# A change to a kernel

A Trainium2 kernel in raw Bass. Each change is traced through the code before it is run; then its result is given, and at the end why.

## The inputs

From the reference program:

~~~python
kernel_name = 'mk_vit_tower_d1_tok_img1024_r4_3a5fec'
~~~

The reference program's inputs, by name, type and shape:

~~~text
x: float32 [32, 3, 96, 96]
L0_tok_W_lin: float32 [256, 768]
L0_tok_b_lin: float32 [256]
L0_tok_class_token: float32 [1, 1, 256]
L0_tok_position_embeddings: float32 [1, 37, 256]
L0_attn_Wq: float32 [256, 256]
L0_attn_Wk: float32 [256, 256]
L0_attn_Wv: float32 [256, 256]
L0_attn_Wc: float32 [256, 256]
L0_ffn_w1: float32 [1024, 256]
L0_ffn_conv_w: float32 [1024, 1, 3]
L0_ffn_conv_b: float32 [1024]
L0_ffn_w2: float32 [256, 1024]
~~~

## The kernel

This version passes the check below. Parts that the changes do not touch are left out, as marked.

~~~python
import concourse.bass as bass
from concourse import mybir
from contextlib import ExitStack
def vit_tower(nc: bass.Bass, x, w_lin, b_lin, cls, pos, wq, wk, wv, wc, w1, conv_w, conv_b, w2, out):
    fp32 = mybir.dt.float32
    fp32r = mybir.dt.float32r
    bf16 = mybir.dt.bfloat16
    ALU = mybir.AluOpType
    ACT = mybir.ActivationFunctionType
    AX = mybir.AxisListType
    P = 128
    B, C, H, W = x.shape
    D, F = w_lin.shape
    HID = w1.shape[0]
    PS = 16
    HP, WP = H // PS, W // PS
    L = HP * WP + 1
    KF = F // P
    KD = D // P
    KH = HID // P
    HB = 16
    NHALF = B // HB
    GI = 8
    G = B // GI
    T = GI * L
    TI = P // L
    TILES = [(i * L, min(TI, GI - i) * L) for i in range(0, GI, TI)]
    NT = len(TILES)
    R = TI * L
    EPS_LN, EPS_K, EPS_Q = 1e-5, 1e-6, 1e-5
    ROUND = 1.5 * 2.0 ** 23
    QMAX = 127.0
    BANK = 512
    NPAIR = 4
    def step_uses(g):
        use = []
        if g < G:
            use += [("hnT", g), ("k", g)]
        if g >= 2:
            use += [("scale", g - 2)]
        if g < G:
            use += [("v", g), ("q", g)]
        if g == 0:
            use += [("x", 1, k) for k in range(KF)] + [("w1T",)]
        if 1 <= g <= G:
            use += [("xqT", g - 1)]
        if g + 1 < G:
            use += [("emb01", g + 1)]
        if g >= 2:
            use += [("f2_01", g - 2), ("f2_2", g - 2)]
        if 1 <= g <= G:
            use += [("f1", g - 1, 0), ("f1", g - 1, 1)]
        if g + 1 < G:
            use += [("emb2", g + 1)]
        if 1 <= g <= G:
            use += [("f1", g - 1, 2)]
        if g < G:
            use += [("wc01", g), ("wc2", g)]
        if g == 0:
            use += [("w2T",)]
        if 1 <= g <= G:
            use += [("f1", g - 1, 3)]
        return use
    ring = [("lin", 0), ("lin", 1)] + [("x", 0, k) for k in range(KF)] + [("emb01", 0), ("emb2", 0), ("wsum",)]
    ring += [u for g in range(G + 2) for u in step_uses(g)]
    pair_of = {key: n % NPAIR for n, key in enumerate(ring)}
    before = {key: ring[n - NPAIR] for n, key in enumerate(ring) if n >= NPAIR}
    with ExitStack() as ctx:
        def sb(name, shape, dt=fp32):
            return ctx.enter_context(nc.sbuf_tensor(name, shape, dt))
        def sem(name):
            return ctx.enter_context(nc.semaphore(name))
        x_sb = sb("x_sb", [HB * HP, C, PS * W])
        x_r = sb("x_r", [HB * HP, C, WP, PS * PS])
# ... lines 75 to 78 left out
        w2q = sb("w2q", [P, KD, HID], bf16)
        w1T = sb("w1T", [P, KD, KH, P], fp32r)
        w2T = sb("w2T", [P, KH, D], bf16)
        cw_sb = sb("cw_sb", [P, KH, 3])
# ... lines 83 to 87 left out
        ones = sb("ones", [P, P])
        image_start = sb("image_start", [P, KD * T])
        minus_half = sb("minus_half", [P, NT])
        wabs = sb("wabs", [P, 2])
        wmean = sb("wmean", [P, 2])
        wscale = sb("wscale", [P, 2])
        wstep = sb("wstep", [P, 2])
# ... lines 95 to 103 left out
        hnT = sb("hnT", [P, KD, T])
        k_sb = sb("k_sb", [P, KD, T])
        kv_sb = sb("kv_sb", [P, KD, T])
        ksum = sb("ksum", [P, KD, T])
        kvsum = sb("kvsum", [P, KD, T])
        krec = sb("krec", [P, KD, T])
# ... lines 110 to 114 left out
        var2 = sb("var2", [R, NT])
        rstd2 = sb("rstd2", [R, NT])
        cen = sb("cen", [R, NT, D])
        cmax = sb("cmax", [R, NT])
        amax1 = sb("amax1", [R, NT])
        step1 = sb("step1", [R, NT])
        inv1 = sb("inv1", [R, NT])
        fac1 = sb("fac1", [R, NT])
        qr = sb("qr", [R, NT, D])
        xq = sb("xq", [R, NT, D])
# ... lines 125 to 127 left out
        act_h = sb("act_h", [P, KH, T])
# ... lines 129 to 134 left out
        s_row = sb("s_row", [P, T])
        z = sb("z", [P, KH, T])
        w1_sb = z[:, :, :].rearrange("p k t -> p (k t)")[:, :KH * D]
        w2_sb = y[:, :, :].rearrange("p k t -> p (k t)")[:, :KD * HID]
        q2 = sb("q2", [P, KH, T], bf16)
        pairs = [ctx.enter_context(nc.psum_tensor(f"pair{i}", [P, 2, BANK], fp32)) for i in range(NPAIR)]
        def pair(key):
            return pairs[pair_of[key]]
        x_in = [[sem(f"x_in{h}_{c}") for c in range(C)] for h in range(NHALF)]
        lin_in, attn_w_in, wc_in, w1_in, w2_in, conv_in = (sem(n) for n in (
            "lin_in", "attn_w_in", "wc_in", "w1_in", "w2_in", "conv_in"))
# ... lines 146 to 150 left out
        w1r_d, w2r_d, w1q_ok, w2q_ok, w1T_ps, w1T_ok, w2T_ps, w2T_ok = (sem(n) for n in (
            "w1r_d", "w2r_d", "w1q_ok", "w2q_ok", "w1T_ps", "w1T_ok", "w2T_ps", "w2T_ok"))
        x_ps, emb_ps, hnT_ps, k_ps, v_ps, q_ps, wc_ps, xqT_ps, f1_ps, max_ps, row_ps, f2_ps = (sem(n) for n in (
            "x_ps", "emb_ps", "hnT_ps", "k_ps", "v_ps", "q_ps", "wc_ps", "xqT_ps", "f1_ps", "max_ps", "row_ps",
            "f2_ps"))
        patches_ok, xT_ok, h1_ok, st1_ok, mv1_ok, var1_ok, rstd1_ok, hn_ok, hnT_ok = (sem(n) for n in (
            "patches_ok", "xT_ok", "h1_ok", "st1_ok", "mv1_ok", "var1_ok", "rstd1_ok", "hn_ok", "hnT_ok"))
        k_ok, kv_ok, keps_ok, ksum_ok, kvsum_ok, krec_ok, mix_ok, tq_ok, o_ok = (sem(n) for n in (
            "k_ok", "kv_ok", "keps_ok", "ksum_ok", "kvsum_ok", "krec_ok", "mix_ok", "tq_ok", "o_ok"))
        h2_ok, st2_ok, mv2_ok, var2_ok, rstd2_ok, cen_ok, cmax_ok, am1_ok, amc1_ok, inv1_ok, fac1_ok = (
            sem(n) for n in ("h2_ok", "st2_ok", "mv2_ok", "var2_ok", "rstd2_ok", "cen_ok", "cmax_ok", "am1_ok",
                             "amc1_ok", "inv1_ok", "fac1_ok"))
        qr_ok, xq_ok, hi_ok, lo_ok = (sem(n) for n in ("qr_ok", "xq_ok", "hi_ok", "lo_ok"))
        tap1_ok, tap0_ok, conv_ok, silu_ok, hmax_ok, am2_ok, amc2_ok, inv2_ok, step2_ok, rep_ok, row_ok = (
            sem(n) for n in ("tap1_ok", "tap0_ok", "conv_ok", "silu_ok", "hmax_ok", "am2_ok", "amc2_ok", "inv2_ok",
                             "step2_ok", "rep_ok", "row_ok"))
        z_ok, q2_ok, out_ok, mv_init = sem("z_ok"), sem("q2_ok"), sem("out_ok"), sem("mv_init")
        def emptied(key):
            what, n = key[0], (key[1] if len(key) > 1 else 0)
            return {
                "lin": (lin_ok, n + 1), "x": (xT_ok, n * KF + key[-1] + 1 if what == "x" else 0),
# ... lines 172 to 175 left out
                "f1": (conv_ok, n * (KH // 2) + key[-1] + 1 if what == "f1" else 0), "scale": (row_ok, n + 1),
                "f2_01": (out_ok, n * NT + 2), "f2_2": (out_ok, n * NT + NT),
            }[what]
        x_v = x.rearrange("b c (hp p) w -> c b hp (p w)", p=PS)
        xT_v = xT[:, :, :].rearrange("p k (b l) -> p k b l", l=L)
        out_v = out.rearrange("b l d -> (b l) d")
        block = ctx.enter_context(nc.Block())
# ... lines 183 to 212 left out
        def _(pool):
# ... lines 214 to 218 left out
            pool.wait_ge(ident_ok, 1)
            nc.gpsimd.tensor_copy(ident_b[:, :], ident[:, :]).then_inc(identb_ok, 1)
            nc.gpsimd.memset(ones[:, :], 1.0).then_inc(ones_ok, 1)
            nc.gpsimd.memset(minus_half[:, :], -0.5).then_inc(small_ok, 1)
            nc.gpsimd.memset(image_start[:, :], 1.0).then_inc(start_z, 1)
            pool.wait_ge(start_z, 1)
            nc.gpsimd.memset(image_start[:, :].rearrange("p (i l) -> p i l", l=L)[:, :, 0], 0.0).then_inc(start_ok, 1)
# ... lines 226 to 229 left out
            def inv_root(var, rstd, var_ok, rstd_ok, g):
                pool.wait_ge(var_ok, g + 1)
                nc.gpsimd.tensor_tensor(rstd[:, :], var[:, :], minus_half[:R, :], ALU.pow).then_inc(rstd_ok, 1)
            def scale_hidden(f):
                pool.wait_ge(row_ok, f + 1)
                for i in range(KH // 2):
                    if f >= 1:
                        pool.wait_ge(q2_ok, 4 * (f - 1) + i + 1)
                    nc.gpsimd.tensor_tensor(z[:, 2 * i:2 * i + 2, :], act_h[:, 2 * i:2 * i + 2, :],
                                            s_row[:, :].unsqueeze(1).to_broadcast([P, 2, T]),
                                            ALU.mult).then_inc(z_ok, 1)
# ... lines 241 to 246 left out
                                        ALU.add).then_inc(r_d, 1)
                pool.wait_ge(r_d, 1)
                nc.gpsimd.tensor_scalar(w_sb[:, :], w_sb[:, :], -ROUND, 1.0, ALU.add, ALU.mult).then_inc(r_d, 1)
            for g in range(G + 2):
                if 1 <= g <= G:
                    inv_root(var2, rstd2, var2_ok, rstd2_ok, g - 1)
                if g >= 2:
                    scale_hidden(g - 2)
                if g + 1 < G:
                    inv_root(var1, rstd1, var1_ok, rstd1_ok, g + 1)
        @block.tensor
        def _(pe):
            def take(key):
                if key in before:
                    pe.wait_ge(*emptied(before[key]))
                return pair(key)
# ... lines 263 to 273 left out
            def transpose_x(half):
                for k in range(KF):
                    c, f0 = k // 2, (k % 2) * P
                    pe.wait_ge(patches_ok, half * C + c + 1)
                    ps = take(("x", half, k))
                    n = HB * HP
                    for wp in range(WP):
                        at = (wp % 3) * n
                        last = nc.tensor.transpose(ps[:, wp // 3, at:at + n], x_r[:, c, wp, f0:f0 + P], ident[:n, :n])
                    last.then_inc(x_ps, 1)
            def embed(g, j):
                t0, n = TILES[j]
                pe.wait_ge(xT_ok, KF * (g * GI // HB + 1))
                ps = take(("emb01" if j == 0 else "emb2", g)) if j != 1 else pair(("emb01", g))
                for k in range(KF):
                    last = nc.tensor.matmul(ps[:n, j % 2, :D], xT[:, k, g * T + t0:g * T + t0 + n], linT[:, k, :],
                                            start=(k == 0), stop=(k == KF - 1))
                last.then_inc(emb_ps, 1)
            def to_channels(g, key, src, src_ok, signal):
                ps = take((key, g))
                for j, (t0, n) in enumerate(TILES):
                    pe.wait_ge(src_ok, g * NT + j + 1)
                    for d in range(KD):
                        last = nc.tensor.transpose(ps[:, d, t0:t0 + n], src[:n, j, d * P:(d + 1) * P], ident[:n, :n])
                last.then_inc(signal, 1)
            def project(g, key, w_sb, signal):
                ps = take((key, g))
                pe.wait_ge(hnT_ok, g + 1)
                for e in range(KD):
                    for d in range(KD):
                        last = nc.tensor.matmul(ps[:, e, :T], w_sb[:, d, e * P:(e + 1) * P], hnT[:, d, :],
                                                start=(d == 0), stop=(d == KD - 1))
                last.then_inc(signal, 1)
# ... lines 307 to 315 left out
            def ffn_up(f, i):
                if i == 0:
                    pe.wait_ge(lo_ok, f + 1)
                    pe.wait_ge(w1T_ok, 1)
                ps = take(("f1", f, i))
                for b in range(2):
                    n = 0
                    for part in (xq_hi, xq_lo):
                        for d in range(KD):
                            last = nc.tensor.matmul(ps[:, b, :T], w1T[:, d, 2 * i + b, :], part[:, d, :],
                                                    start=(n == 0), stop=(n == 2 * KD - 1))
                            n += 1
                last.then_inc(f1_ps, 1)
# ... lines 329 to 340 left out
            def ffn_down(f):
                pe.wait_ge(q2_ok, KH // 2 * (f + 1))
                pe.wait_ge(w2T_ok, 1)
                for j, (t0, n) in enumerate(TILES):
                    if j != 1:
                        ps = take(("f2_01" if j == 0 else "f2_2", f))
                    for k in range(KH):
                        last = nc.tensor.matmul(ps[:n, j % 2, :D], q2[:, k, t0:t0 + n], w2T[:, k, :],
                                                start=(k == 0), stop=(k == KH - 1))
                    last.then_inc(f2_ps, 1)
# ... lines 351 to 355 left out
            def transpose_up_weights():
                pe.wait_ge(identb_ok, 1)
                pe.wait_ge(w1q_ok, 1)
                ps = take(("w1T",))[:, :, :].bitcast(bf16)
                for d in range(KD):
                    for k in range(KH):
                        last = nc.tensor.transpose(ps[:, d, k * P:(k + 1) * P], w1q[:, k, d * P:(d + 1) * P],
                                                   ident_b[:, :])
                last.then_inc(w1T_ps, 1)
            def transpose_down_weights():
                pe.wait_ge(w2q_ok, 1)
                ps = take(("w2T",))[:, :, :].bitcast(bf16)
                w2v = w2q[:, :, :].rearrange("p d (c k) -> p d k c", k=KH)
                for k in range(KH):
                    for d in range(KD):
                        at = (k % 4) * D + d * P
                        last = nc.tensor.transpose(ps[:, k // 4, at:at + P], w2v[:, d, k, :], ident_b[:, :])
                last.then_inc(w2T_ps, 1)
# ... lines 374 to 376 left out
            for j in range(NT):
                embed(0, j)
            weight_sum()
            for g in range(G + 2):
                f, e = g - 1, g - 2
                if g == 0:
                    pe.wait_ge(attn_w_in, 48)
                if g < G:
                    to_channels(g, "hnT", hn, hn_ok, hnT_ps)
                    project(g, "k", wk_sb, k_ps)
# ... lines 387 to 391 left out
                    ffn_row(e)
                if g < G:
                    project(g, "q", wq_sb, q_ps)
                if g == 0:
                    transpose_x(1)
                    transpose_up_weights()
                if 0 <= f < G:
                    to_channels(f, "xqT", xq, xq_ok, xqT_ps)
                if g + 1 < G:
                    embed(g + 1, 0)
                if e >= 0:
                    ffn_down(e)
                if 0 <= f < G:
                    ffn_up(f, 0)
                if g + 1 < G:
                    embed(g + 1, 1)
                if 0 <= f < G:
                    ffn_up(f, 1)
                if g + 1 < G:
                    embed(g + 1, 2)
                if 0 <= f < G:
                    ffn_up(f, 2)
                if g == 0:
                    pe.wait_ge(wc_in, 16)
                if g < G:
                    attn_out(g)
                if g == 0:
                    transpose_down_weights()
                if 0 <= f < G:
                    ffn_up(f, 3)
        @block.scalar
        def _(act):
# ... lines 424 to 430 left out
            def collect_x(half):
                for k in range(KF):
                    act.wait_ge(x_ps, half * KF + k + 1)
                    n = HB * HP
                    for b in range(2):
                        dst = xT_v[:, k, half * HB:(half + 1) * HB, 1:].rearrange("p b (hp wp) -> p wp b hp", wp=WP)
                        last = nc.scalar.copy(dst[:, 3 * b:3 * b + 3],
                                              pair(("x", half, k))[:, b, :3 * n].rearrange(
                                                  "p (w b h) -> p w b h", w=3, b=HB))
                    last.then_inc(xT_ok, 1)
# ... lines 441 to 450 left out
                if g >= 1:
                    act.wait_ge(o_ok, g)
                nc.scalar.activation(tq[:, :, :], pair(("q", g))[:, :, :T], ACT.Tanh, scale=0.5).then_inc(tq_ok, 1)
            def conv_middle(f, i):
                act.wait_ge(f1_ps, f * (KH // 2) + i + 1)
                if f >= 1:
                    act.wait_ge(silu_ok, (f - 1) * (KH // 2) + i + 1)
                for b in range(2):
                    k = 2 * i + b
                    nc.scalar.activation(y[:, k, :], pair(("f1", f, i))[:, b, :T], ACT.Identity, bias=cb_sb[:, k:k + 1],
                                         scale=cw_sb[:, k, 1:2]).then_inc(tap1_ok, 1)
            def silu(f, i):
                act.wait_ge(conv_ok, f * (KH // 2) + i + 1)
                if f >= 1:
                    act.wait_ge(z_ok, (f - 1) * (KH // 2) + i + 1)
                    act.wait_ge(hmax_ok, f)
                nc.scalar.activation(act_h[:, 2 * i:2 * i + 2, :], y[:, 2 * i:2 * i + 2, :],
                                     ACT.Silu).then_inc(silu_ok, 1)
# ... lines 469 to 481 left out
                nc.scalar.copy(xq_hi[:, :, :], pair(("xqT", g))[:, :, :T]).then_inc(hi_ok, 1)
            collect_x(0)
            weight_sums()
            for g in range(G + 2):
                f, e = g - 1, g - 2
                if g < G:
                    if g >= 1:
                        act.wait_ge(q_ps, g)
                    evacuate(("hnT", g), hnT_ps, g + 1, hnT[:, :, :], hnT_ok)
                    keys_exp(g)
                if e >= 0:
                    scale_row(e)
                if g < G:
                    query_tanh(g)
                if g == 0:
                    collect_x(1)
                    act.wait_ge(w1T_ps, 1)
                    nc.scalar.copy(w1T[:, :, :, :].rearrange("p d k c -> p d (k c)"),
                                   pair(("w1T",))[:, :, :].bitcast(bf16)).then_inc(w1T_ok, 1)
                    act.wait_ge(w2T_ps, 1)
                    nc.scalar.copy(w2T[:, :, :].rearrange("p (a b) d -> p a (b d)", a=2),
                                   pair(("w2T",))[:, :, :].bitcast(bf16)).then_inc(w2T_ok, 1)
                    act.wait_ge(conv_in, 32)
                if 0 <= f < G:
                    collect_hi(f)
                    for i in range(KH // 2):
                        conv_middle(f, i)
                    for i in range(KH // 2):
                        silu(f, i)
        @block.vector
        def _(dve):
            def regroup(half):
                for c in range(C):
                    dve.wait_ge(x_in[half][c], 16)
                    if half >= 1:
                        dve.wait_ge(x_ps, (half - 1) * KF + (c + 1) * KF // C)
                    nc.vector.tensor_copy(x_r[:, c, :, :].rearrange("r w (p q) -> r w p q", q=PS),
                                          x_sb[:, c, :].rearrange("r (p w q) -> r w p q", p=PS, q=PS)).then_inc(
                                              patches_ok, 1)
            def embed_add(g, j):
                    t0, n = TILES[j]
                    if g >= 2:
                        dve.wait_ge(h2_ok, (g - 1) * NT)
                    dve.wait_ge(emb_ps, g * NT + j + 1)
                    ps = pair(("emb01" if j < 2 else "emb2", g))
                    nc.vector.tensor_tensor(h1[:n, g % 2, j, :], ps[:n, j % 2, :D], pos_sb[:n, :], ALU.add).then_inc(h1_ok, 1)
# ... lines 528 to 547 left out
                first = k_sb[:, :, :].rearrange("p d (i l) -> p d i l", l=L)[:, :, :, 0]
                dve.wait_ge(kv_ok, g + 1)
                nc.vector.tensor_scalar(first, first, EPS_K, None, ALU.add).then_inc(keps_ok, 1)
            def running_mean(g):
                dve.wait_ge(start_ok, 1)
                dve.wait_ge(keps_ok, g + 1)
                nc.vector.tensor_tensor_scan(ksum[:, :, :].rearrange("p d t -> p (d t)"), image_start[:, :],
                                             k_sb[:, :, :].rearrange("p d t -> p (d t)"), 0.0, ALU.mult,
                                             ALU.add).then_inc(ksum_ok, 1)
                nc.vector.tensor_tensor_scan(kvsum[:, :, :].rearrange("p d t -> p (d t)"), image_start[:, :],
                                             kv_sb[:, :, :].rearrange("p d t -> p (d t)"), 0.0, ALU.mult,
                                             ALU.add).then_inc(kvsum_ok, 1)
                dve.wait_ge(ksum_ok, g + 1)
                nc.vector.reciprocal(krec[:, :, :], ksum[:, :, :]).then_inc(krec_ok, 1)
                dve.wait_ge(krec_ok, g + 1)
                dve.wait_ge(kvsum_ok, g + 1)
                nc.vector.tensor_tensor(mix[:, :, :], kvsum[:, :, :], krec[:, :, :], ALU.mult).then_inc(mix_ok, 1)
                dve.wait_ge(mix_ok, g + 1)
                dve.wait_ge(tq_ok, g + 1)
                if g >= 1:
                    dve.wait_ge(wc_ps, g * NT)
                nc.vector.scalar_tensor_tensor(o_t[:, :, :].rearrange("p d t -> p (d t)"),
                                               tq[:, :, :].rearrange("p d t -> p (d t)"), 1.0,
                                               mix[:, :, :].rearrange("p d t -> p (d t)"), ALU.add,
                                               ALU.mult).then_inc(o_ok, 1)
# ... lines 573 to 578 left out
                    nc.vector.scalar_tensor_tensor(h2[:n, g % 2, j, :], ps[:n, j % 2, :D], 0.5, h1[:n, g % 2, j, :], ALU.mult,
                                                   ALU.add).then_inc(h2_ok, 1)
            def token_scales(g):
                for j, (t0, n) in enumerate(TILES):
                    nc.vector.tensor_scalar(cen[:n, j, :], h2[:n, g % 2, j, :], mv2[:n, j, 0:1], None,
                                            ALU.subtract).then_inc(cen_ok, 1)
                for j, (t0, n) in enumerate(TILES):
                    dve.wait_ge(cen_ok, g * NT + j + 1)
                    nc.vector.tensor_reduce(cmax[:n, j:j + 1], cen[:n, j, :], AX.X, ALU.max,
                                            apply_absolute_value=True).then_inc(cmax_ok, 1)
                dve.wait_ge(rstd2_ok, g + 1)
                dve.wait_ge(cmax_ok, g * NT + NT)
                nc.vector.tensor_tensor(amax1[:, :], cmax[:, :], rstd2[:, :], ALU.mult).then_inc(am1_ok, 1)
                dve.wait_ge(am1_ok, g + 1)
                nc.vector.tensor_scalar(step1[:, :], amax1[:, :], EPS_Q, 1.0 / QMAX, ALU.max, ALU.mult).then_inc(amc1_ok, 1)
                dve.wait_ge(amc1_ok, g + 1)
                nc.vector.reciprocal(inv1[:, :], step1[:, :]).then_inc(inv1_ok, 1)
                dve.wait_ge(inv1_ok, g + 1)
                nc.vector.tensor_tensor(fac1[:, :], inv1[:, :], rstd2[:, :], ALU.mult)
                nc.vector.tensor_scalar(step1[:, :], step1[:, :], wmean[:R, 0:1], None, ALU.mult).then_inc(fac1_ok, 1)
            def quantise_tokens(g):
                dve.wait_ge(fac1_ok, g + 1)
                if g >= 1:
                    dve.wait_ge(xqT_ps, g)
                for j, (t0, n) in enumerate(TILES):
                    nc.vector.tensor_scalar(qr[:n, j, :], cen[:n, j, :], fac1[:n, j:j + 1], ROUND, ALU.mult,
                                            ALU.add).then_inc(qr_ok, 1)
                for j, (t0, n) in enumerate(TILES):
                    dve.wait_ge(qr_ok, g * NT + j + 1)
                    nc.vector.tensor_scalar(xq[:n, j, :], qr[:n, j, :], ROUND, step1[:n, j:j + 1], ALU.subtract,
                                            ALU.mult).then_inc(xq_ok, 1)
            def collect_lo(g):
                dve.wait_ge(hi_ok, g + 1)
                nc.vector.tensor_tensor(xq_lo[:, :, :], pair(("xqT", g))[:, :, :T], xq_hi[:, :, :].bitcast(fp32),
                                        ALU.subtract).then_inc(lo_ok, 1)
            def conv_sides(f, i):
                ps = pair(("f1", f, i))
                yv = y[:, :, :].rearrange("p k (i l) -> p k i l", l=L)
                for b in range(2):
                    k, v = 2 * i + b, ps[:, b, :T].rearrange("p (i l) -> p i l", l=L)
                    dve.wait_ge(tap1_ok, f * KH + k + 1)
                    nc.vector.scalar_tensor_tensor(yv[:, k, :, 1:], v[:, :, :L - 1], cw_sb[:, k, 0:1], yv[:, k, :, 1:],
                                                   ALU.mult, ALU.add).then_inc(tap0_ok, 1)
                for b in range(2):
                    k, v = 2 * i + b, ps[:, b, :T].rearrange("p (i l) -> p i l", l=L)
                    dve.wait_ge(tap0_ok, f * KH + k + 1)
                    last = nc.vector.scalar_tensor_tensor(yv[:, k, :, :L - 1], v[:, :, 1:], cw_sb[:, k, 2:3],
                                                          yv[:, k, :, :L - 1], ALU.mult, ALU.add)
                last.then_inc(conv_ok, 1)
            def hidden_max(f):
                dve.wait_ge(silu_ok, (f + 1) * (KH // 2))
                if f >= 1:
                    dve.wait_ge(max_ps, f)
                nc.vector.tensor_reduce(hmax[:, :], act_h[:, :, :].rearrange("p k t -> p t k"), AX.X, ALU.max,
                                        apply_absolute_value=True).then_inc(hmax_ok, 1)
# ... lines 634 to 644 left out
                dve.wait_ge(inv2_ok, f + 1)
                nc.vector.tensor_copy(s_rep[:, :, :], inv2[:, :].unsqueeze(2).to_broadcast([R, NT, P])).then_inc(rep_ok, 1)
            def quantise_hidden(f):
                for i in range(KH // 2):
                    dve.wait_ge(z_ok, f * (KH // 2) + i + 1)
                    if f >= 1:
                        dve.wait_ge(f2_ps, f * NT)
                    nc.vector.tensor_scalar(q2[:, 2 * i:2 * i + 2, :], z[:, 2 * i:2 * i + 2, :], ROUND, ROUND, ALU.add,
                                            ALU.subtract).then_inc(q2_ok, 1)
            def finish(f):
                dve.wait_ge(step2_ok, f + 1)
                for j, (t0, n) in enumerate(TILES):
                    dve.wait_ge(f2_ps, f * NT + j + 1)
                    if f >= 2:
                        dve.wait_ge(stored[f % 2], 16 * NT * (f // 2))
                    ps = pair(("f2_01" if j < 2 else "f2_2", f))
                    nc.vector.scalar_tensor_tensor(o_sb[:n, f % 2, j, :], ps[:n, j % 2, :D], step2[:n, j:j + 1],
                                                   h2[:n, f % 2, j, :], ALU.mult, ALU.add).then_inc(out_ok, 1)
# ... lines 663 to 667 left out
            def first_moments(g):
                moments(g, h1, h1_ok, stats, mv, var1, st1_ok, mv1_ok, var1_ok)
            def second_moments(g):
                moments(g, h2, h2_ok, stats2, mv2, var2, st2_ok, mv2_ok, var2_ok)
            def clip_weights(w_sb, wqq, r_d, ok):
                dve.wait_ge(r_d, 2)
                nc.vector.tensor_scalar(wqq[:, :, :].rearrange("p a b -> p (a b)"), w_sb[:, :], 1.0, -1.0, ALU.min,
                                        ALU.max).then_inc(ok, 1)
# ... lines 676 to 681 left out
            nc.vector.tensor_scalar(wmean[:, :], pair(("wsum",))[:, 0, 0:2], 1.0 / (HID * D), 1e-5, ALU.mult,
                                    ALU.max).then_inc(wmean_d, 1)
            dve.wait_ge(wmean_d, 1)
            nc.vector.reciprocal(wscale[:, :], wmean[:, :]).then_inc(wscale_ok, 1)
            for g in range(G + 2):
                f, e = g - 1, g - 2
                if e >= 0:
                    hidden_max(e)
                if 0 <= f < G:
                    second_moments(f)
                if e >= 0:
                    hidden_scales(e)
                if 0 <= f < G:
                    token_scales(f)
                    quantise_tokens(f)
                if g < G:
                    key_values(g)
                if e >= 0:
                    quantise_hidden(e)
                if g == 0:
                    regroup(1)
                    clip_weights(w1_sb, w1q, w1r_d, w1q_ok)
                if 0 <= f < G:
                    collect_lo(f)
                if g < G:
                    running_mean(g)
                if g == 0:
                    clip_weights(w2_sb, w2q, w2r_d, w2q_ok)
                if 0 <= f < G:
                    conv_sides(f, 0)
                if e >= 0:
                    finish(e)
                if g + 1 < G:
                    embed_add(g + 1, 0)
                    embed_add(g + 1, 1)
                if 0 <= f < G:
                    conv_sides(f, 1)
                if g + 1 < G:
                    embed_add(g + 1, 2)
# ... lines 721 to 723 left out
                    residual(g)
                if 0 <= f < G:
                    conv_sides(f, 3)
                if g + 1 < G:
                    first_moments(g + 1)
                    normalise(g + 1)
_INS = ['x', 'L0_tok_W_lin', 'L0_tok_b_lin', 'L0_tok_class_token', 'L0_tok_position_embeddings', 'L0_attn_Wq',
        'L0_attn_Wk', 'L0_attn_Wv', 'L0_attn_Wc', 'L0_ffn_w1', 'L0_ffn_conv_w', 'L0_ffn_conv_b', 'L0_ffn_w2']
_OUTS = [((32, 37, 256), 'float32')]
def kernel(**inputs):
# ... lines 734 to 739 left out
    for name in _INS:
        a = _np.ascontiguousarray(inputs[name])
        arrays[f"in_{name}_dram"] = a
        args.append(nc.dram_tensor(f"in_{name}_dram", a.shape, _mybir.dt.from_np(a.dtype), kind="ExternalInput").ap())
    for i, (shape, dtype) in enumerate(_OUTS):
        dt = _mybir.dt.from_np(_np.dtype(dtype))
        args.append(nc.dram_tensor(f"out_{i}_dram", shape, dt, kind="ExternalOutput").ap())
# ... lines 747 to 751 left out
~~~

## The check

Each version is built for the chip and then run in the instruction-level simulator with its race detector on. The run must end, and the outputs must be finite and agree with the reference within bounds. A version can fail by a data race, a semaphore race, a deadlock, NaN or inf, wrong values, a read of memory that it has not written, or a refusal by the build. The simulator fills memory that was never written with NaN and refuses most reads of bytes that still belong to an earlier tile.

## Change 1, to the kernel above

~~~diff
--- before.py
+++ after.py
@@ -32,36 +32,18 @@
     QMAX = 127.0
     BANK = 512
     NPAIR = 4
+    BY_POOL = (1, 3)
     def step_uses(g):
-        use = []
-        if g < G:
-            use += [("hnT", g), ("k", g)]
-        if g >= 2:
-            use += [("scale", g - 2)]
-        if g < G:
-            use += [("v", g), ("q", g)]
-        if g == 0:
-            use += [("x", 1, k) for k in range(KF)] + [("w1T",)]
-        if 1 <= g <= G:
-            use += [("xqT", g - 1)]
-        if g + 1 < G:
-            use += [("emb01", g + 1)]
-        if g >= 2:
-            use += [("f2_01", g - 2), ("f2_2", g - 2)]
-        if 1 <= g <= G:
-            use += [("f1", g - 1, 0), ("f1", g - 1, 1)]
-        if g + 1 < G:
-            use += [("emb2", g + 1)]
-        if 1 <= g <= G:
-            use += [("f1", g - 1, 2)]
-        if g < G:
-            use += [("wc01", g), ("wc2", g)]
-        if g == 0:
-            use += [("w2T",)]
-        if 1 <= g <= G:
-            use += [("f1", g - 1, 3)]
+        f, e = g - 1, g - 2
+        att, up, down, nxt = g < G, 0 <= f < G, e >= 0, g + 1 < G
+        f2 = [("f2_01", e), ("f2_2", e)] * down
+        use = [("hnT", g), ("k", g)] * att + [("scale", e)] * down + [("v", g), ("q", g)] * att
+        use += ([("x", 1, k) for k in range(KF)] + [("w2T",)]) * (g == 1)
+        use += [("xqT", f)] * up + [("emb01", g + 1)] * (nxt and g > 0) + f2 * att
+        use += [("f1", f, 0), ("f1", f, 1)] * up + f2 * (not att) + [("emb2", g + 1)] * nxt
+        use += [("f1", f, 2)] * up + [("wc01", g), ("wc2", g)] * att + [("w1T",)] * (g == 0) + [("f1", f, 3)] * up
         return use
-    ring = [("lin", 0), ("lin", 1)] + [("x", 0, k) for k in range(KF)] + [("emb01", 0), ("emb2", 0), ("wsum",)]
+    ring = [("lin", 0), ("lin", 1)] + [("x", 0, k) for k in range(KF)] + [("emb01", 0), ("emb2", 0), ("wsum",), ("emb01", 1)]
     ring += [u for g in range(G + 2) for u in step_uses(g)]
     pair_of = {key: n % NPAIR for n, key in enumerate(ring)}
     before = {key: ring[n - NPAIR] for n, key in enumerate(ring) if n >= NPAIR}
@@ -88,6 +70,7 @@
         ones = sb("ones", [P, P])
         image_start = sb("image_start", [P, KD * T])
         minus_half = sb("minus_half", [P, NT])
+        round_sb = sb("round_sb", [P, 1])
         wabs = sb("wabs", [P, 2])
         wmean = sb("wmean", [P, 2])
         wscale = sb("wscale", [P, 2])
@@ -165,6 +148,7 @@
             sem(n) for n in ("tap1_ok", "tap0_ok", "conv_ok", "silu_ok", "hmax_ok", "am2_ok", "amc2_ok", "inv2_ok",
                              "step2_ok", "rep_ok", "row_ok"))
         z_ok, q2_ok, out_ok, mv_init = sem("z_ok"), sem("q2_ok"), sem("out_ok"), sem("mv_init")
+        tap2_ok, tap2_added, zv_ok, regrouped = sem("tap2_ok"), sem("tap2_added"), sem("zv_ok"), sem("regrouped")
         def emptied(key):
             what, n = key[0], (key[1] if len(key) > 1 else 0)
             return {
@@ -176,6 +160,8 @@
                 "f1": (conv_ok, n * (KH // 2) + key[-1] + 1 if what == "f1" else 0), "scale": (row_ok, n + 1),
                 "f2_01": (out_ok, n * NT + 2), "f2_2": (out_ok, n * NT + NT),
             }[what]
+        def by_dve(f):
+            return KH // 4 if f == G - 1 else 0
         x_v = x.rearrange("b c (hp p) w -> c b hp (p w)", p=PS)
         xT_v = xT[:, :, :].rearrange("p k (b l) -> p k b l", l=L)
         out_v = out.rearrange("b l d -> (b l) d")
@@ -219,6 +205,7 @@
             pool.wait_ge(ident_ok, 1)
             nc.gpsimd.tensor_copy(ident_b[:, :], ident[:, :]).then_inc(identb_ok, 1)
             nc.gpsimd.memset(ones[:, :], 1.0).then_inc(ones_ok, 1)
+            nc.gpsimd.memset(round_sb[:, :], ROUND)
             nc.gpsimd.memset(minus_half[:, :], -0.5).then_inc(small_ok, 1)
             nc.gpsimd.memset(image_start[:, :], 1.0).then_inc(start_z, 1)
             pool.wait_ge(start_z, 1)
@@ -230,11 +217,31 @@
             def inv_root(var, rstd, var_ok, rstd_ok, g):
                 pool.wait_ge(var_ok, g + 1)
                 nc.gpsimd.tensor_tensor(rstd[:, :], var[:, :], minus_half[:R, :], ALU.pow).then_inc(rstd_ok, 1)
+            def regroup(half):
+                for c in range(C):
+                    pool.wait_ge(x_in[half][c], 16)
+                    pool.wait_ge(x_ps, (half - 1) * KF + (c + 1) * KF // C)
+                    nc.gpsimd.tensor_scalar(x_r[:, c, :, :].rearrange("r w (p q) -> r w p q", q=PS),
+                                            x_sb[:, c, :].rearrange("r (p w q) -> r w p q", p=PS, q=PS), 1.0, 1.0,
+                                            ALU.mult, ALU.mult).then_inc(regrouped, 1)
+            def round_tokens(g):
+                if g >= 1:
+                    pool.wait_ge(xqT_ps, g)
+                pool.wait_ge(fac1_ok, g + 1)
+                for j, (t0, n) in enumerate(TILES):
+                    pool.wait_ge(qr_ok, g * NT + j + 1)
+                    nc.gpsimd.tensor_scalar(xq[:n, j, :], qr[:n, j, :], -ROUND, step1[:n, j:j + 1], ALU.add,
+                                            ALU.mult).then_inc(xq_ok, 1)
+            def add_last_tap(f, i):
+                pool.wait_ge(conv_ok, f * (KH // 2) + i + 1)
+                yv, uv = (t[:, 2 * i:2 * i + 2, :].rearrange("p k (i l) -> p k i l", l=L)[:, :, :, :L - 1]
+                          for t in (y, act_h))
+                nc.gpsimd.tensor_tensor(yv, yv, uv, ALU.add).then_inc(tap2_added, 1)
             def scale_hidden(f):
                 pool.wait_ge(row_ok, f + 1)
-                for i in range(KH // 2):
+                for i in range(by_dve(f), KH // 2):
                     if f >= 1:
-                        pool.wait_ge(q2_ok, 4 * (f - 1) + i + 1)
+                        pool.wait_ge(q2_ok, KH // 2 * (f - 1) + i + 1)
                     nc.gpsimd.tensor_tensor(z[:, 2 * i:2 * i + 2, :], act_h[:, 2 * i:2 * i + 2, :],
                                             s_row[:, :].unsqueeze(1).to_broadcast([P, 2, T]),
                                             ALU.mult).then_inc(z_ok, 1)
@@ -247,13 +254,20 @@
                                         ALU.add).then_inc(r_d, 1)
                 pool.wait_ge(r_d, 1)
                 nc.gpsimd.tensor_scalar(w_sb[:, :], w_sb[:, :], -ROUND, 1.0, ALU.add, ALU.mult).then_inc(r_d, 1)
+            regroup(1)
             for g in range(G + 2):
-                if 1 <= g <= G:
-                    inv_root(var2, rstd2, var2_ok, rstd2_ok, g - 1)
-                if g >= 2:
-                    scale_hidden(g - 2)
+                f, e = g - 1, g - 2
+                if 0 <= f < G:
+                    round_tokens(f)
+                if e >= 0:
+                    scale_hidden(e)
+                if 0 <= f < G:
+                    for i in BY_POOL:
+                        add_last_tap(f, i)
                 if g + 1 < G:
                     inv_root(var1, rstd1, var1_ok, rstd1_ok, g + 1)
+                if g < G:
+                    inv_root(var2, rstd2, var2_ok, rstd2_ok, g)
         @block.tensor
         def _(pe):
             def take(key):
@@ -274,7 +288,7 @@
             def transpose_x(half):
                 for k in range(KF):
                     c, f0 = k // 2, (k % 2) * P
-                    pe.wait_ge(patches_ok, half * C + c + 1)
+                    pe.wait_ge(regrouped if half else patches_ok, c + 1)
                     ps = take(("x", half, k))
                     n = HB * HP
                     for wp in range(WP):
@@ -377,10 +391,10 @@
             for j in range(NT):
                 embed(0, j)
             weight_sum()
+            embed(1, 0)
+            pe.wait_ge(attn_w_in, 48)
             for g in range(G + 2):
                 f, e = g - 1, g - 2
-                if g == 0:
-                    pe.wait_ge(attn_w_in, 48)
                 if g < G:
                     to_channels(g, "hnT", hn, hn_ok, hnT_ps)
                     project(g, "k", wk_sb, k_ps)
@@ -392,21 +406,22 @@
                     ffn_row(e)
                 if g < G:
                     project(g, "q", wq_sb, q_ps)
-                if g == 0:
+                if g == 1:
                     transpose_x(1)
-                    transpose_up_weights()
+                    transpose_down_weights()
                 if 0 <= f < G:
                     to_channels(f, "xqT", xq, xq_ok, xqT_ps)
                 if g + 1 < G:
-                    embed(g + 1, 0)
-                if e >= 0:
+                    if g > 0:
+                        embed(g + 1, 0)
+                    embed(g + 1, 1)
+                if e >= 0 and g < G:
                     ffn_down(e)
                 if 0 <= f < G:
                     ffn_up(f, 0)
-                if g + 1 < G:
-                    embed(g + 1, 1)
-                if 0 <= f < G:
                     ffn_up(f, 1)
+                if e >= 0 and g >= G:
+                    ffn_down(e)
                 if g + 1 < G:
                     embed(g + 1, 2)
                 if 0 <= f < G:
@@ -416,7 +431,7 @@
                 if g < G:
                     attn_out(g)
                 if g == 0:
-                    transpose_down_weights()
+                    transpose_up_weights()
                 if 0 <= f < G:
                     ffn_up(f, 3)
         @block.scalar
@@ -451,6 +466,13 @@
                 if g >= 1:
                     act.wait_ge(o_ok, g)
                 nc.scalar.activation(tq[:, :, :], pair(("q", g))[:, :, :T], ACT.Tanh, scale=0.5).then_inc(tq_ok, 1)
+            def scale_tokens(g):
+                act.wait_ge(fac1_ok, g + 1)
+                if g >= 1:
+                    act.wait_ge(xq_ok, g * NT)
+                for j, (t0, n) in enumerate(TILES):
+                    nc.scalar.activation(qr[:n, j, :], cen[:n, j, :], ACT.Identity, bias=round_sb[:n, :],
+                                         scale=fac1[:n, j:j + 1]).then_inc(qr_ok, 1)
             def conv_middle(f, i):
                 act.wait_ge(f1_ps, f * (KH // 2) + i + 1)
                 if f >= 1:
@@ -459,8 +481,19 @@
                     k = 2 * i + b
                     nc.scalar.activation(y[:, k, :], pair(("f1", f, i))[:, b, :T], ACT.Identity, bias=cb_sb[:, k:k + 1],
                                          scale=cw_sb[:, k, 1:2]).then_inc(tap1_ok, 1)
+                if i in BY_POOL:
+                    if f >= 1:
+                        act.wait_ge(z_ok, f * (KH // 2))
+                        act.wait_ge(hmax_ok, f)
+                    for b in range(2):
+                        k = 2 * i + b
+                        src = pair(("f1", f, i))[:, b, :T].rearrange("p (i l) -> p i l", l=L)[:, :, 1:]
+                        dst = act_h[:, k, :].rearrange("p (i l) -> p i l", l=L)[:, :, :L - 1]
+                        nc.scalar.activation(dst, src, ACT.Copy, scale=cw_sb[:, k, 2:3]).then_inc(tap2_ok, 1)
             def silu(f, i):
                 act.wait_ge(conv_ok, f * (KH // 2) + i + 1)
+                if i in BY_POOL:
+                    act.wait_ge(tap2_added, f * len(BY_POOL) + BY_POOL.index(i) + 1)
                 if f >= 1:
                     act.wait_ge(z_ok, (f - 1) * (KH // 2) + i + 1)
                     act.wait_ge(hmax_ok, f)
@@ -482,6 +515,7 @@
                 nc.scalar.copy(xq_hi[:, :, :], pair(("xqT", g))[:, :, :T]).then_inc(hi_ok, 1)
             collect_x(0)
             weight_sums()
+            act.wait_ge(conv_in, 32)
             for g in range(G + 2):
                 f, e = g - 1, g - 2
                 if g < G:
@@ -489,32 +523,36 @@
                         act.wait_ge(q_ps, g)
                     evacuate(("hnT", g), hnT_ps, g + 1, hnT[:, :, :], hnT_ok)
                     keys_exp(g)
+                if 0 <= f < G:
+                    scale_tokens(f)
                 if e >= 0:
                     scale_row(e)
                 if g < G:
                     query_tanh(g)
                 if g == 0:
-                    collect_x(1)
                     act.wait_ge(w1T_ps, 1)
                     nc.scalar.copy(w1T[:, :, :, :].rearrange("p d k c -> p d (k c)"),
                                    pair(("w1T",))[:, :, :].bitcast(bf16)).then_inc(w1T_ok, 1)
+                if g == 1:
+                    collect_x(1)
                     act.wait_ge(w2T_ps, 1)
                     nc.scalar.copy(w2T[:, :, :].rearrange("p (a b) d -> p a (b d)", a=2),
                                    pair(("w2T",))[:, :, :].bitcast(bf16)).then_inc(w2T_ok, 1)
-                    act.wait_ge(conv_in, 32)
                 if 0 <= f < G:
                     collect_hi(f)
                     for i in range(KH // 2):
                         conv_middle(f, i)
-                    for i in range(KH // 2):
+                        if f == G - 1 and i >= 1:
+                            silu(f, i - 1)
+                    for i in range(KH // 2 if f < G - 1 else 0):
                         silu(f, i)
+                    if f == G - 1:
+                        silu(f, KH // 2 - 1)
         @block.vector
         def _(dve):
             def regroup(half):
                 for c in range(C):
                     dve.wait_ge(x_in[half][c], 16)
-                    if half >= 1:
-                        dve.wait_ge(x_ps, (half - 1) * KF + (c + 1) * KF // C)
                     nc.vector.tensor_copy(x_r[:, c, :, :].rearrange("r w (p q) -> r w p q", q=PS),
                                           x_sb[:, c, :].rearrange("r (p w q) -> r w p q", p=PS, q=PS)).then_inc(
                                               patches_ok, 1)
@@ -548,7 +586,7 @@
                 first = k_sb[:, :, :].rearrange("p d (i l) -> p d i l", l=L)[:, :, :, 0]
                 dve.wait_ge(kv_ok, g + 1)
                 nc.vector.tensor_scalar(first, first, EPS_K, None, ALU.add).then_inc(keps_ok, 1)
-            def running_mean(g):
+            def running_sums(g):
                 dve.wait_ge(start_ok, 1)
                 dve.wait_ge(keps_ok, g + 1)
                 nc.vector.tensor_tensor_scan(ksum[:, :, :].rearrange("p d t -> p (d t)"), image_start[:, :],
@@ -557,9 +595,13 @@
                 nc.vector.tensor_tensor_scan(kvsum[:, :, :].rearrange("p d t -> p (d t)"), image_start[:, :],
                                              kv_sb[:, :, :].rearrange("p d t -> p (d t)"), 0.0, ALU.mult,
                                              ALU.add).then_inc(kvsum_ok, 1)
+            def running_mean(g, between):
                 dve.wait_ge(ksum_ok, g + 1)
-                nc.vector.reciprocal(krec[:, :, :], ksum[:, :, :]).then_inc(krec_ok, 1)
-                dve.wait_ge(krec_ok, g + 1)
+                for d in range(KD):
+                    nc.vector.reciprocal(krec[:, d, :], ksum[:, d, :]).then_inc(krec_ok, 1)
+                    if d == 0:
+                        between()
+                dve.wait_ge(krec_ok, KD * (g + 1))
                 dve.wait_ge(kvsum_ok, g + 1)
                 nc.vector.tensor_tensor(mix[:, :, :], kvsum[:, :, :], krec[:, :, :], ALU.mult).then_inc(mix_ok, 1)
                 dve.wait_ge(mix_ok, g + 1)
@@ -579,6 +621,8 @@
                     nc.vector.scalar_tensor_tensor(h2[:n, g % 2, j, :], ps[:n, j % 2, :D], 0.5, h1[:n, g % 2, j, :], ALU.mult,
                                                    ALU.add).then_inc(h2_ok, 1)
             def token_scales(g):
+                if g >= 1:
+                    dve.wait_ge(qr_ok, g * NT)
                 for j, (t0, n) in enumerate(TILES):
                     nc.vector.tensor_scalar(cen[:n, j, :], h2[:n, g % 2, j, :], mv2[:n, j, 0:1], None,
                                             ALU.subtract).then_inc(cen_ok, 1)
@@ -588,6 +632,8 @@
                                             apply_absolute_value=True).then_inc(cmax_ok, 1)
                 dve.wait_ge(rstd2_ok, g + 1)
                 dve.wait_ge(cmax_ok, g * NT + NT)
+                if g >= 1:
+                    dve.wait_ge(xq_ok, g * NT)
                 nc.vector.tensor_tensor(amax1[:, :], cmax[:, :], rstd2[:, :], ALU.mult).then_inc(am1_ok, 1)
                 dve.wait_ge(am1_ok, g + 1)
                 nc.vector.tensor_scalar(step1[:, :], amax1[:, :], EPS_Q, 1.0 / QMAX, ALU.max, ALU.mult).then_inc(amc1_ok, 1)
@@ -596,17 +642,6 @@
                 dve.wait_ge(inv1_ok, g + 1)
                 nc.vector.tensor_tensor(fac1[:, :], inv1[:, :], rstd2[:, :], ALU.mult)
                 nc.vector.tensor_scalar(step1[:, :], step1[:, :], wmean[:R, 0:1], None, ALU.mult).then_inc(fac1_ok, 1)
-            def quantise_tokens(g):
-                dve.wait_ge(fac1_ok, g + 1)
-                if g >= 1:
-                    dve.wait_ge(xqT_ps, g)
-                for j, (t0, n) in enumerate(TILES):
-                    nc.vector.tensor_scalar(qr[:n, j, :], cen[:n, j, :], fac1[:n, j:j + 1], ROUND, ALU.mult,
-                                            ALU.add).then_inc(qr_ok, 1)
-                for j, (t0, n) in enumerate(TILES):
-                    dve.wait_ge(qr_ok, g * NT + j + 1)
-                    nc.vector.tensor_scalar(xq[:n, j, :], qr[:n, j, :], ROUND, step1[:n, j:j + 1], ALU.subtract,
-                                            ALU.mult).then_inc(xq_ok, 1)
             def collect_lo(g):
                 dve.wait_ge(hi_ok, g + 1)
                 nc.vector.tensor_tensor(xq_lo[:, :, :], pair(("xqT", g))[:, :, :T], xq_hi[:, :, :].bitcast(fp32),
@@ -614,16 +649,22 @@
             def conv_sides(f, i):
                 ps = pair(("f1", f, i))
                 yv = y[:, :, :].rearrange("p k (i l) -> p k i l", l=L)
+                if i in BY_POOL:
+                    dve.wait_ge(tap2_ok, 2 * (f * len(BY_POOL) + BY_POOL.index(i) + 1))
                 for b in range(2):
                     k, v = 2 * i + b, ps[:, b, :T].rearrange("p (i l) -> p i l", l=L)
                     dve.wait_ge(tap1_ok, f * KH + k + 1)
-                    nc.vector.scalar_tensor_tensor(yv[:, k, :, 1:], v[:, :, :L - 1], cw_sb[:, k, 0:1], yv[:, k, :, 1:],
-                                                   ALU.mult, ALU.add).then_inc(tap0_ok, 1)
-                for b in range(2):
-                    k, v = 2 * i + b, ps[:, b, :T].rearrange("p (i l) -> p i l", l=L)
-                    dve.wait_ge(tap0_ok, f * KH + k + 1)
-                    last = nc.vector.scalar_tensor_tensor(yv[:, k, :, :L - 1], v[:, :, 1:], cw_sb[:, k, 2:3],
-                                                          yv[:, k, :, :L - 1], ALU.mult, ALU.add)
+                    last = nc.vector.scalar_tensor_tensor(yv[:, k, :, 1:], v[:, :, :L - 1], cw_sb[:, k, 0:1],
+                                                          yv[:, k, :, 1:], ALU.mult, ALU.add)
+                    if i not in BY_POOL:
+                        last.then_inc(tap0_ok, 1)
+                if i not in BY_POOL:
+                    done = f * (KH - 2 * len(BY_POOL)) + 2 * sum(m not in BY_POOL for m in range(i))
+                    for b in range(2):
+                        k, v = 2 * i + b, ps[:, b, :T].rearrange("p (i l) -> p i l", l=L)
+                        dve.wait_ge(tap0_ok, done + b + 1)
+                        last = nc.vector.scalar_tensor_tensor(yv[:, k, :, :L - 1], v[:, :, 1:], cw_sb[:, k, 2:3],
+                                                              yv[:, k, :, :L - 1], ALU.mult, ALU.add)
                 last.then_inc(conv_ok, 1)
             def hidden_max(f):
                 dve.wait_ge(silu_ok, (f + 1) * (KH // 2))
@@ -645,8 +686,16 @@
                 dve.wait_ge(inv2_ok, f + 1)
                 nc.vector.tensor_copy(s_rep[:, :, :], inv2[:, :].unsqueeze(2).to_broadcast([R, NT, P])).then_inc(rep_ok, 1)
             def quantise_hidden(f):
+                for i in range(by_dve(f)):
+                    dve.wait_ge(row_ok, f + 1)
+                    nc.vector.tensor_tensor(z[:, 2 * i:2 * i + 2, :], act_h[:, 2 * i:2 * i + 2, :],
+                                            s_row[:, :].unsqueeze(1).to_broadcast([P, 2, T]),
+                                            ALU.mult).then_inc(zv_ok, 1)
                 for i in range(KH // 2):
-                    dve.wait_ge(z_ok, f * (KH // 2) + i + 1)
+                    if i < by_dve(f):
+                        dve.wait_ge(zv_ok, i + 1)
+                    else:
+                        dve.wait_ge(z_ok, f * (KH // 2) + i + 1 - by_dve(f))
                     if f >= 1:
                         dve.wait_ge(f2_ps, f * NT)
                     nc.vector.tensor_scalar(q2[:, 2 * i:2 * i + 2, :], z[:, 2 * i:2 * i + 2, :], ROUND, ROUND, ALU.add,
@@ -688,33 +737,33 @@
                 if e >= 0:
                     hidden_max(e)
                 if 0 <= f < G:
-                    second_moments(f)
+                    token_scales(f)
                 if e >= 0:
                     hidden_scales(e)
-                if 0 <= f < G:
-                    token_scales(f)
-                    quantise_tokens(f)
                 if g < G:
                     key_values(g)
+                    running_sums(g)
+                if 0 <= f < G:
+                    collect_lo(f)
+                if f == G - 1:
+                    conv_sides(f, 0)
+                    conv_sides(f, 1)
                 if e >= 0:
                     quantise_hidden(e)
+                if g < G:
+                    def between():
+                        if 0 < g < G - 1:
+                            embed_add(g + 1, 0)
+                            embed_add(g + 1, 1)
+                    running_mean(g, between)
                 if g == 0:
-                    regroup(1)
                     clip_weights(w1_sb, w1q, w1r_d, w1q_ok)
-                if 0 <= f < G:
-                    collect_lo(f)
-                if g < G:
-                    running_mean(g)
-                if g == 0:
-                    clip_weights(w2_sb, w2q, w2r_d, w2q_ok)
-                if 0 <= f < G:
+                    embed_add(1, 0)
+                    embed_add(1, 1)
+                if g < G and e >= 0:
+                    finish(e)
+                if 0 <= f < G - 1:
                     conv_sides(f, 0)
-                if e >= 0:
-                    finish(e)
-                if g + 1 < G:
-                    embed_add(g + 1, 0)
-                    embed_add(g + 1, 1)
-                if 0 <= f < G:
                     conv_sides(f, 1)
                 if g + 1 < G:
                     embed_add(g + 1, 2)
@@ -724,9 +773,16 @@
                     residual(g)
                 if 0 <= f < G:
                     conv_sides(f, 3)
+                if g >= G:
+                    finish(e)
                 if g + 1 < G:
                     first_moments(g + 1)
+                if g < G:
+                    second_moments(g)
+                if g + 1 < G:
                     normalise(g + 1)
+                if g == 0:
+                    clip_weights(w2_sb, w2q, w2r_d, w2q_ok)
 _INS = ['x', 'L0_tok_W_lin', 'L0_tok_b_lin', 'L0_tok_class_token', 'L0_tok_position_embeddings', 'L0_attn_Wq',
         'L0_attn_Wk', 'L0_attn_Wv', 'L0_attn_Wc', 'L0_ffn_w1', 'L0_ffn_conv_w', 'L0_ffn_conv_b', 'L0_ffn_w2']
 _OUTS = [((32, 37, 256), 'float32')]
~~~

### Trace

1. The diff in order:
   - `step_uses` is rewritten: `("x",1,k)` and `("w2T",)` move to g==1, `("w1T",)` moves to the end of g==0, f2 moves, and `emb01(g+1)` is listed only for g>0.
   - `ring` gains `("emb01",1)` after `("wsum",)`.
   - `round_sb` [P,1] is added, with semaphores `tap2_ok`, `tap2_added`, `zv_ok`, `regrouped` and helper `by_dve`.
   - Pool gets a memset of `round_sb`, `regroup(1)`, `round_tokens`, `add_last_tap`, a shorter `scale_hidden`, and reordered `inv_root` calls.
   - PE: `transpose_x` waits on `regrouped` for half 1, `embed(1,0)` precedes the loop, and the `ffn_down` and weight transposes move.
   - Act: `scale_tokens`, third taps into `act_h`, interleaved `silu` for f=G-1, and a moved `conv_in` wait.
   - DVE: `regroup(1)` and `quantise_tokens` are removed. `running_sums` and `running_mean(g, between)` are split, `krec_ok` counts KD per step, `conv_sides` has two forms, `quantise_hidden` scales its first pairs, and the loop is reordered.

2. Constants. B=32 and GI=8 give G=4. L=37, T=296, TI=3, NT=3, tiles (0,111), (111,111), (222,74). D=256 gives KD=2. The transposes use KF=6, and `q2_ok` counts of 4 per step in the old code give KH//2=4. `round_sb` adds 4 bytes per partition, so no space sum is needed.

3. Pool's `regroup(1)`: does it overwrite `x_r` too soon? It waits `x_in[1][c]` at 16 and `x_ps` at 2, 4, 6 for c=0, 1, 2. Channel c of half 0 is read by transposes k=2c and 2c+1, whose increments reach exactly those counts. `transpose_x(1)` waits `regrouped` at c+1. Both engines may touch SBUF, and with these waits the `x_r` handover is ordered. The load of the second half into `x_sb` is in `load_x`, which is left out.

4. Token rounding. `scale_tokens(f)` waits `fac1_ok` f+1 and, for f≥1, `xq_ok` 3f before overwriting `qr`. `round_tokens(f)` waits `xqT_ps` f and `qr_ok` 3f+j+1. `token_scales(g)` waits `qr_ok` 3g before rewriting `cen`, and `xq_ok` 3g before rewriting `step1`. `fac1` is rewritten after both waits. These reuses are closed. `round_sb` is written by Pool before the loop. Act reads it behind `fac1_ok`, which follows DVE's wait on `rstd2_ok`, incremented by a later Pool instruction. Pool's own completion of that memset has no separate increment. The eight cores need not move together, but each serves its own partitions, as the Trainium skill's GPSIMD Engine Reference says, and the later Pool increment needs all cores past it.

5. Third tap and `act_h`. For f=1, `conv_middle(1,1)` waits `z_ok` 4. Pool runs `round_tokens(1)`, `scale_hidden(0)`, then the tap additions, so 4 is reached without needing `conv_middle(1,1)`. `scale_row(0)` is ahead of it on Act. For f=3, `z_ok` 12 comes from `scale_hidden(2)`, where `by_dve(2)` is 0. `conv_sides(3,1)` waits `tap2_ok` 2*(6+0+1)=14, which is three earlier groups of four plus two. That is consistent.

6. Non-pool taps: KH=8, so `done` for f=0 is 0 at i=0 and 2 at i=2, and for f=1 it is 4. Increments are 4 per f. The counts match. `krec_ok` is incremented twice a step and waited at 2(g+1).

7. PSUM ring, start of the program: index 0-1 lin, 2-7 x, 8 `emb01(0)`, 9 `emb2(0)`, 10 `wsum`, 11 `emb01(1)`. Then `step_uses(0)`: att is true, up and down false, nxt true. It yields 12 `hnT(0)`, 13 `k(0)`, 14 `v(0)`, 15 `q(0)`, 16 `emb2(1)`, 17 `wc01(0)`, 18 `wc2(0)`, 19 `w1T`. With NPAIR=4, the predecessors are 12→8, 13→9, 14→10, 15→11. So `before[("q",0)]` is `("emb01",1)`, and both use pair 3.

8. Does PE reach the work that empties `emb01(1)` before it needs `q(0)`? Before the loop PE issues only `embed(1, 0)`, which fills half 0 of that pair. In the loop at g=0, `project(g, "q", wq_sb, q_ps)` opens with `ps = take((key, g))`, and `take` executes `pe.wait_ge(*emptied(before[key]))`. The `emptied` entry for `emb01` is left out. The pair's readers, however, are `embed_add(1,0)` and `embed_add(1,1)`, both taking `pair(("emb01" if j < 2 else "emb2", g))` and incrementing `h1_ok`. A wait meaning "emptied" for n=1 therefore needs those reads done, analogous to the printed f2_01 entry `n * NT + 2`, so 5.

9. `embed_add(1,1)` waits `emb_ps` at 1*3+1+1=5. Those increments are three from `embed(0,j)`, one from `embed(1,0)`, and the fifth from `embed(1,1)`. In PE's code `embed(g + 1, 1)` stands after `project(g, "q", ...)` in step 0. PE would thus wait on `q(0)` for an emptying that needs its own later instruction.

10. Could a weaker hidden count, satisfied by `embed_add(1,0)` alone, save it? DVE at g=0 runs `key_values(0)`, `running_sums(0)`, then `running_mean(0, between)`. `between` acts only when `0 < g < G - 1`, so it does nothing. `running_mean(0)` then executes `dve.wait_ge(tq_ok, g + 1)`, that is 1. `embed_add(1, 0)` and `embed_add(1, 1)` come after it. `tq_ok` is incremented only by `query_tanh(0)`, which reads the `q(0)` pair, itself filled by `project(0,"q")`. So even `embed_add(1,0)` lies behind the blocked projection: PE waits on DVE, DVE on Act, Act on PE.

11. Did the old version have this? There index 11 was `hnT(0)`, and `q(0)` at 14 followed `wsum` at 10, which is emptied before the loop. `emb01(1)` came later in the ring. The cycle is created by the added ring entry together with the placement of `embed(1, 1)` and the `embed_add` calls.

12. Remaining places. In step 4 the ring runs `scale(2)`, `xqT(3)`, `f1(3,0)`, `f1(3,1)`, `f2_01(2)`, `f2_2(2)`, `f1(3,2)`, `f1(3,3)`, and PE's printed order agrees. `f1(3,2)` needs only `conv_ok` 13, which DVE gives before `quantise_hidden(2)`. No second cycle shows there. Step 0's `w1T` at 19 follows `q(0)` at 15, and it is never reached.

13. Weighing. The hidden `load_x` and `key_values` remain unseen, but no printed access before the block is unordered, and the new Pool operands are SBUF only. The ring cycle of steps 7 to 10 holds on every schedule, in the first group, and does not depend on the exact hidden count so long as it stands for a read of `emb01(1)`. The forecast is that PE stops at `take(("q", 0))` and the run never ends.

Verdict before the run: it deadlocks (chance of passing: 4 in 100).

### Result

The version deadlocked.

~~~text
DeadlockException: Deadlock detected!
simulate(): machine quiescent with 21 timeline(s) still parked — deadlock:
  core 0 I-1002: parked on SemWait { wait: SyncWait { sync_type: semaphore, id: 145, ant_name: Some("q_ps"), wait_mode: sem_ge_imm, wait_value: Some(1), wait_reg: None }, receive_overhead_ns: 8 }
  core 0 I-1304: parked on SemWait { wait: SyncWait { sync_type: semaphore, id: 168, ant_name: Some("tq_ok"), wait_mode: sem_ge_imm, wait_value: Some(1), wait_reg: None }, receive_overhead_ns: 7 }
[cut]
~~~

## Trying a fix

Steps 7 to 10 hold. The cut message shows `q_ps` and `tq_ok` both awaited at 1: `project(0, "q")` never finishes and `query_tanh(0)` never runs. With the ring kept as it is, the repair must fill both halves of `emb01(1)` before `q(0)`, and read both before DVE's `tq_ok` wait.

~~~diff
--- before.py
+++ after.py
@@ -393,4 +393,5 @@
             weight_sum()
             embed(1, 0)
+            embed(1, 1)
             pe.wait_ge(attn_w_in, 48)
             for g in range(G + 2):
@@ -415,5 +416,5 @@
                     if g > 0:
                         embed(g + 1, 0)
-                    embed(g + 1, 1)
+                        embed(g + 1, 1)
                 if e >= 0 and g < G:
                     ffn_down(e)
@@ -753,5 +754,5 @@
                 if g < G:
                     def between():
-                        if 0 < g < G - 1:
+                        if g < G - 1:
                             embed_add(g + 1, 0)
                             embed_add(g + 1, 1)
@@ -759,6 +760,4 @@
                 if g == 0:
                     clip_weights(w1_sb, w1q, w1r_d, w1q_ok)
-                    embed_add(1, 0)
-                    embed_add(1, 1)
                 if g < G and e >= 0:
                     finish(e)
~~~

DVE can reach `between` in step 0 after k and v alone, with `emb_ps` already at 5, so both adds finish and `q(0)` gets its pair. The ring and the order of `h1_ok` increments stay as they were. `h1` half 1 is fresh. The later ring steps show no second cycle. The risk left is a race or another wait in unprinted helpers, which the early stop could have hidden. Chance of passing: 82 in 100.

The patched version passed the check.

The run confirms that the patched version ends and passes in the simulator; it was not run on a chip. The patch cures the fault and keeps the early `embed(1, 0)`. It gives up some freedom: `project(0, "q")` now waits behind DVE's scans and the adds in `between`. The forecast's path to `between` rests partly on the left-out `key_values` and `emptied` lines. The four hunks were run together only; none was tried alone.

## Why change 1 failed

The rule that decides the case comes from `take` and `before`: a reuse of a ring pair must not wait for a reader that itself waits for the reuse's result, or for a write that the reusing engine issues only after that wait. Here `embed_add(1, 0)` and `embed_add(1, 1)` were such readers, and `embed(1, 1)` was such a write. Before the change `("q",0)` reused the pair of `("wsum",)`, whose reader on DVE stands before the loop, so no such cycle arose. The waits are real semaphore waits, and the Trainium skill's page Debugging Trainium Hangs names an unsatisfiable set of waits as a cause, so a chip would hang too (not run).

The trace in hindsight. The forecast was right. Steps 7 to 10 decided it and hold. Steps 8 and 9 inferred the left-out `emb01` entry of `emptied`; step 10 removed most of that dependence. Step 3 left `load_x` open, and the pass of the patched version settles that doubt for the simulator.

To carry over. When a key is added to a PSUM ring or moved in it, find for each key the one that reuses its pair. Check that every write of the old key is issued ahead of the reuse's own wait, and that no write or read of the old key stands behind a wait for the new key's result.
